# A change to a kernel

A Trainium2 kernel in raw Bass. Each change is traced through the code before it is run; then its result is given, and at the end why.

## The inputs

From the reference program:

~~~python
kernel_name = 'mk_sandwich_d1_jaxref_r8_8ca1ba'
_drawn_inputs = setup_inputs
def setup_inputs(seed: int=0):
    np.random.seed(seed)
    _w = jnp.asarray
    def _L0_attn_setup():
        import jax, jax.numpy as jnp
        import numpy as np
        key = jax.random.key(seed)
        k1, k2, k3, k4 = jax.random.split(key, 4)
        B, S, D_in, D_state, D_out = (8, 256, 128, 128, 128)
        x = jax.random.normal(k1, (B, S, D_in), dtype=jnp.float32)
        A = jax.random.uniform(k2, (D_state,), dtype=jnp.float32) * 0.1
        B_w = jax.random.uniform(k3, (D_state, D_in), dtype=jnp.float32, minval=-0.01, maxval=0.01)
        bound = 1.0 / np.sqrt(D_state)
        kw, kb = jax.random.split(k4)
        Wo = jax.random.uniform(kw, (D_out, D_state), dtype=jnp.float32, minval=-bound, maxval=bound)
        bo = jax.random.uniform(kb, (D_out,), dtype=jnp.float32, minval=-bound, maxval=bound)
        return {'x': x, 'A': A, 'B_w': B_w, 'Wo': Wo, 'bo': bo}
    _L0_attn_in = _L0_attn_setup()
    def _L0_ffn_setup():
        import jax, jax.numpy as jnp
        import numpy as np
        B, S, H = (2, 256, 128)
        E, I, K = (8, 512, 2)
        def _moe_forward(x, gate_w, wg, wu, wd):
            b, s, h = x.shape
            x_flat = x.reshape(-1, h)
            logits = x_flat @ gate_w.T
            top_v, top_i = jax.lax.top_k(logits, K)
            probs = jax.nn.softmax(top_v.astype(jnp.float32), axis=-1).astype(logits.dtype)
            one_hot = jax.nn.one_hot(top_i, E, dtype=probs.dtype)
            combine = jnp.einsum('tk,tke->et', probs, one_hot)
            def body(acc, ws):
                wge, wue, wde, we = ws
                hidden = jax.nn.silu(x_flat @ wge.T) * (x_flat @ wue.T)
                return (acc + we[:, None] * (hidden @ wde.T), None)
            out, _ = jax.lax.scan(body, jnp.zeros_like(x_flat), (wg, wu, wd, combine))
            return out.reshape(b, s, h)
        key = jax.random.key(seed)
        ks = jax.random.split(key, 5)
        scale_h = 1.0 / np.sqrt(H)
        scale_i = 1.0 / np.sqrt(I)
        x = jax.random.normal(ks[0], (B, S, H), dtype=jnp.float32)
        gate_w = jax.random.normal(ks[1], (E, H), dtype=jnp.float32) * scale_h
        wg = jax.random.normal(ks[2], (E, I, H), dtype=jnp.float32) * scale_h
        wu = jax.random.normal(ks[3], (E, I, H), dtype=jnp.float32) * scale_h
        wd = jax.random.normal(ks[4], (E, H, I), dtype=jnp.float32) * scale_i
        return {'x': x, 'gate_w': gate_w, 'wg': wg, 'wu': wu, 'wd': wd}
    _L0_ffn_in = _L0_ffn_setup()
    _d = {'L0_attn_x': _L0_attn_in['x'], 'L0_attn_A': _L0_attn_in['A'], 'L0_attn_B_w': _L0_attn_in['B_w'], 'L0_attn_Wo': _L0_attn_in['Wo'], 'L0_attn_bo': _L0_attn_in['bo'], 'L0_ffn_gate_w': _L0_ffn_in['gate_w'], 'L0_ffn_wg': _L0_ffn_in['wg'], 'L0_ffn_wu': _L0_ffn_in['wu'], 'L0_ffn_wd': _L0_ffn_in['wd']}
    _x0 = _d['L0_attn_x']
    _d['L0_attn_x'] = jax.random.normal(jax.random.fold_in(jax.random.key(seed), 1), (32, 256, 128), dtype=_x0.dtype)
    del _x0
    return _d
def setup_inputs(seed=0):
    import zlib
    import numpy as np
    out = dict(_drawn_inputs(seed))
    spreads = {}
    factors = {}
    for name, (base, spread) in spreads.items():
        noise = np.random.default_rng([zlib.crc32(name.encode()), seed]).standard_normal(out[name].shape)
        drawn = base * np.exp(spread * noise) if base else spread * noise
        out[name] = jnp.asarray(drawn.astype(out[name].dtype))
    for name, factor in factors.items():
        out[name] = (out[name] * factor).astype(out[name].dtype)
    return out
~~~

## The kernel

This version passes the check below. Parts that the changes do not touch are left out, as marked.

~~~python
from contextlib import ExitStack
import concourse.bass as bass
from concourse import mybir
F32 = mybir.dt.float32
F32R = mybir.dt.float32r
BF16 = mybir.dt.bfloat16
I32 = mybir.dt.int32
U32 = mybir.dt.uint32
ALU = mybir.AluOpType
ACT = mybir.ActivationFunctionType
AX = mybir.AxisListType
P = 128
EPS = 1e-5
def wait_for(eng, sem, value):
# ... lines 15 to 25 stand in the diff
        step(1, 1)
        lo = 2
    if lo < hi:
        with eng.Fori(lo // 2, hi // 2) as i:
            step(2 * i, 0)
            step(2 * i + 1, 1)
def build(nc, x, A, B_w, Wo, bo, gate_w, w_gate, w_up, w_down, out):
    NB, S, D = x.shape
    E, I, _ = w_gate.shape
    TPT = P // NB
    NT = S // TPT
    GT = 4
    NG = NT // GT
    NCH = 4
    GPC = NG // NCH
    IC = I // P
    NTOK = NT * P
# ... lines 43 to 48 stand in the diff
    x_sorted = nc.dram_tensor("x_sorted", [ROWS, D], F32, kind="Internal").ap()
    y_listed = nc.dram_tensor("y_listed", [MT * P, D], F32, kind="Internal").ap()
    ctx = ExitStack()
    with ctx:
        def sb(name, shape, dt=F32):
            return ctx.enter_context(nc.sbuf_tensor(name, shape, dt))
        def sem(name):
            return ctx.enter_context(nc.semaphore(name))
        ps = ctx.enter_context(nc.psum_tensor("ps", [P, 8, 512], F32))
        X = sb("X", [P, NT, D])
        H = sb("H", [P, NT, P])
# ... lines 60 to 64 left out
        ones_bf = sb("ones_bf", [P, P], BF16)
        ones_f = sb("ones_f", [P, P])
        below_f = sb("below_f", [E, E])
# ... lines 68 to 74 stand in the diff
        a_col = sb("a_col", [P, 1])
# ... lines 76 to 86 stand in the diff
        xeT_hi, xeT_lo = sb("xeT_hi", [P, 2, P], F32R), sb("xeT_lo", [P, 2, P], F32R)
        y_out = sb("y_out", [P, 2, D])
        xe = wstage[:, 0, :].rearrange("p (b d) -> p b d", b=XB)
        u_step = ps[:, 7, :]
        st = sb("st", [P, 2, GT, 6])
        mv = sb("mv", [P, 2, GT, 2])
        ve = sb("ve", [P, 2, GT])
        rs = sb("rs", [P, 2, GT])
# ... lines 95 to 108 left out
        pos = sb("pos", [P, 2, NT], I32)
        pos_w = sb("pos_w", [P, 2, 2, GT], I32)
        margin = sb("margin", [P, NT])
# ... lines 112 to 124 stand in the diff
        w_in = (w_in0, w_in1)
        pool_k, const_ok = sem("pool_k"), sem("const_ok")
        prep_t, prep_c = sem("prep_t"), sem("prep_c")
        w_t, w_hi_ok, w_lo_ok = sem("w_t"), sem("w_hi_ok"), sem("w_lo_ok")
        ln1_st, ln1_mv, ln1_ve, ln1_rs, ln1_x = (sem("ln1_" + n) for n in ("st", "mv", "ve", "rs", "x"))
        ln1_t, ln1_xT, bx_mm, bx_ok = sem("ln1_t"), sem("ln1_xT"), sem("bx_mm"), sem("bx_ok")
        u_ok, h_ok = sem("u_ok"), sem("h_ok")
        hs_ok, o_mm, o_st, o_mv, o_ve, o_rs, o_nm, o_n, x1_ok = (
            sem("o_" + n) for n in ("hs", "mm", "st", "mv", "ve", "rs", "nm", "n", "x1"))
        l2_st, l2_mv, l2_ve, l2_rs, l2_x, l2_t, l2_xT = (
            sem("l2_" + n) for n in ("st", "mv", "ve", "rs", "x", "t", "xT"))
# ... lines 136 to 158 stand in the diff
        def wg_parts(e):
            return [w[:, bass.ds(e * I, I)].rearrange("p (k i) -> p k i", k=IC) for w in (wg_hi, wg_lo)]
        def wu_parts(e):
            return [w[:, bass.ds(e * I, I)].rearrange("p (k i) -> p k i", k=IC) for w in (wu_hi, wu_lo)]
# ... lines 163 to 167 left out
        def _(sp):
            for c in range(NCH):
                for s in range(TPT):
                    sp.dma_start(X[s * NB:(s + 1) * NB, c * (NT // NCH):(c + 1) * (NT // NCH), :],
                                 x[:, c * (S // NCH) + s:(c + 1) * (S // NCH):TPT, :]).then_inc(x_in[c], 16)
                if c == 0:
                    sp.dma_start(small_w[:, 0, :], B_w).then_inc(small_in, 16)
                    sp.dma_start(small_w[:, 1, :], Wo).then_inc(small_in, 16)
# ... lines 176 to 181 stand in the diff
                    wait_for(sp, w_t, n - 1)
                    if which < 2:
                        src = w[bass.ds(e, 1), :, :].rearrange("a (k p) d -> p (a k) d", p=P)
                    else:
                        src = w[bass.ds(e, 1), :, :].rearrange("a d (k i) -> d (a k) i", i=P)
                    sp.dma_start(tiles4(wstage, u), src).then_inc(w_in[u], 16)
# ... lines 188 to 193 left out
            sp.wait_ge(w_t, NW)
            sp.wait_ge(tiles_ok, 1)
            sp.wait_ge(tailed, 16 * E)
            sp.wait_ge(fill_ok, 16 * E)
# ... lines 198 to 210 stand in the diff
                for b in range(XB):
                    load_rows(XB * i + b, b)
                    store_rows(XB * i + b - XB, b % 2)
            for b in range(XB):
                store_rows(MT - XB + b, b % 2)
            def store_out(g, u):
                sp.wait_ge(f_ok, g + 1)
                for s in range(TPT):
                    dst = out.rearrange("b (g t s) d -> g s b t d", t=GT, s=TPT)
                    sp.dma_start(dst[bass.ds(g, 1), s].rearrange("a b t d -> (a b) t d"),
                                 tiles4(tmp, u)[s * NB:(s + 1) * NB]).then_inc(out_ok[u], 16)
            in_pairs(sp, 0, NG, store_out)
            for u in range(2):
                sp.wait_ge(out_ok[u], 16 * TPT * NG // 2)
        @block.gpsimd
        def _(pool):
            pool.memset(ident[:], 0.0).then_inc(pool_k, 1)
            pool.memset(below[:], 0.0).then_inc(pool_k, 1)
            pool.memset(below_f[:], 0.0).then_inc(pool_k, 1)
            pool.memset(ones_bf[:], 1.0).then_inc(const_ok, 1)
# ... lines 231 to 236 stand in the diff
                               pattern=[[-1, P]], channel_multiplier=1).then_inc(const_ok, 1)
            pool.affine_select(out=below[:], in_=below[:], compare_op=ALU.is_ge, fill=1.0, base=0,
                               pattern=[[-1, P]], channel_multiplier=1).then_inc(const_ok, 1)
            pool.affine_select(out=below_f[:], in_=below_f[:], compare_op=ALU.is_ge, fill=1.0, base=0,
                               pattern=[[-1, E]], channel_multiplier=1).then_inc(const_ok, 1)
            iota = dict(allow_small_or_imprecise_dtypes=True)
            pool.iota(expert_id[:], [[0, GT], [1, E]], base=0, channel_multiplier=0, **iota).then_inc(const_ok, 1)
            pool.iota(expert_row[:], [[0, GT], [CAP, E]], base=0, channel_multiplier=0, **iota).then_inc(const_ok, 1)
            pool.iota(tile_no[:], [[1, MT]], base=0, channel_multiplier=0, **iota).then_inc(const_ok, 1)
# ... lines 246 to 252 stand in the diff
                def step(g, u):
                    pool.wait_ge(ready, g + 1)
                    pool.tensor_tensor(rs_[:, u, :], ve_[:, u, :], half[:], ALU.pow).then_inc(done, 1)
                return step
            in_pairs(pool, 0, NG, power(ve, rs, ln1_ve, ln1_rs))
            def route(g, u):
                pool.wait_ge(o_ve, g + 1)
                pool.tensor_tensor(rs[:, u, :], ve[:, u, :], half[:], ALU.pow).then_inc(o_rs, 1)
                pool.wait_ge(o_n, GT * g + GT)
                pool.tensor_tensor(X[:, bass.ds(GT * g, GT), :], X[:, bass.ds(GT * g, GT), :],
                                   tiles4(tmp, u), ALU.add).then_inc(x1_ok, 1)
# ... lines 264 to 266 left out
                pool.tensor_copy(pos[:, :, bass.ds(GT * g, GT)], pos_w[:, u, :, :]).then_inc(pos_kept, 1)
                for k in range(GT):
                    for c in range(2):
                        pool.indirect_dma_start(
                            out=x_sorted, out_offset=bass.IndirectOffsetOnAxis(
                                ap=pos_w[:, u, c, k:k + 1], axis=0),
                            in_=xh2[:, u, k * P:(k + 1) * P], in_offset=None,
                            bounds_check=ROWS - 1, oob_is_err=False).then_inc(scat[u], 16)
            in_pairs(pool, 0, NG, route)
            pool.wait_ge(tail_ok, 1)
            for e in range(E):
# ... lines 278 to 306 stand in the diff
            pe.transpose(ps[:, 0, 2 * P:2 * P + E], gate_in[:], ident[0:E, 0:E]).then_inc(prep_t, 1)
            pe.wait_ge(prep_c, 4)
            def bx_group(g, u):
# ... lines 310 to 316 left out
                pe.matmul(ps[:, 2 + u, :], BwT[:], tmp[:, u, :], start=True, stop=True).then_inc(bx_mm, 1)
# ... lines 318 to 329 left out
            def attend(g, u):
# ... lines 331 to 357 left out
                for k in range(GT - 1):
                    last = pe.matmul(rk[:, k + 1:GT, :], ones_bf[:],
                                     mem[:, u, k:k + 1, :].broadcast_to([P, GT - 1 - k, E]),
                                     start=False, stop=k == GT - 2)
                last.then_inc(rk_mm, 1)
            in_pairs(pe, 0, NG, attend)
            pe.wait_ge(ms_ok, NG)
# ... lines 365 to 376 stand in the diff
            def t_x(n, b, i):
                pe.wait_ge(xe_in[b], 16 * i + 16)
# ... lines 379 to 386 stand in the diff
                wait_for(pe, hid_ok, n - 1)
                for b, hi, lo in ((0, wg_hi, wg_lo), (2, wu_hi, wu_lo)):
                    acc = ps[:, b + u, :]
                    pe.matmul(acc, xeT_hi[:, u, :], hi[:, bass.ds(e * I, I)], start=True, stop=False)
                    pe.matmul(acc, xeT_hi[:, u, :], lo[:, bass.ds(e * I, I)], start=False, stop=False)
                    last = pe.matmul(acc, xeT_lo[:, u, :], hi[:, bass.ds(e * I, I)], start=False, stop=True)
                last.then_inc(gu_mm, 1)
# ... lines 394 to 400 left out
            def down(n, u, e):
                pe.wait_ge(hT_hi_ok, n + 1)
                pe.wait_ge(hT_lo_ok, n + 1)
                wait_for(pe, y_ok, n)
                for k in range(IC):
                    h, l = hT_hi[:, u, k * P:(k + 1) * P], hT_lo[:, u, k * P:(k + 1) * P]
                    pe.matmul(ps[:, 7, 0:2 * D], h, wd[:, bass.ds((e * IC + k) * 2 * D, 2 * D)],
                              start=k == 0, stop=False, skip_group_check=True)
# ... lines 409 to 438 stand in the diff
            act.activation(decay[:], a_col[:], ACT.Exp, scale=-1.0).then_inc(prep_c, 1)
            def bx_group(g, u):
                act.wait_ge(ln1_t, g + 1)
                wait_for(act, bx_mm, g - 1)
                act.copy(tmp[:, u, :], ps[:, u, :]).then_inc(ln1_xT, 1)
                act.wait_ge(bx_mm, g + 1)
                act.copy(H[:, bass.ds(GT * g, GT), :], tiles4(ps, 2 + u)).then_inc(bx_ok, 1)
            in_pairs(act, 0, NG, bx_group)
            for which, parts in enumerate((wg_parts, wu_parts, wd_parts)):
                def high(e, u, which=which, parts=parts):
                    act.wait_ge(w_t, which * E + e + 1)
                    act.copy(parts(e)[0], tiles4(ps, 4 + u)).then_inc(w_hi_ok, 1)
# ... lines 451 to 458 left out
            def attend(g, u):
# ... lines 460 to 464 left out
                for k in range(GT):
                    act.activation(tmp[:, u, k * P:(k + 1) * P], ps[:, 4 + u, k * P:(k + 1) * P], ACT.Identity,
                                   bias=nmr[:, u, k:k + 1], scale=rs[:, u, k:k + 1]).then_inc(o_n, 1)
# ... lines 468 to 494 left out
            with act.Fori(2, MT // 2) as i:
                for u in range(2):
                    n = 2 * i + u
                    xe_high(n, u)
                    hT_high(n - 2, u)
# ... lines 500 to 505 stand in the diff
            dve.tensor_scalar(a_col[:], a_col[:], 10.0, None, ALU.min).then_inc(prep_c, 1)
            dve.wait_ge(prep_t, 1)
            dve.tensor_copy(BwT[:], ps[:, 0, 0:P]).then_inc(prep_c, 1)
            dve.tensor_copy(WoT[:], ps[:, 0, P:2 * P]).then_inc(prep_c, 1)
            dve.tensor_copy(gateT[:], ps[:, 0, 2 * P:2 * P + E]).then_inc(prep_c, 1)
# ... lines 511 to 517 stand in the diff
                dve.tensor_scalar(ve_[:, u, :], mv_[:, u, :, 1], EPS, None, ALU.add).then_inc(s_ve, 1)
            def ln1(g, u):
                wait_for(dve, ln1_rs, g - 1)
                stats(lambda k: X[:, bass.ds(GT * g + k, 1), :], g, st, mv, ve, u, ln1_st, ln1_mv, ln1_ve)
                dve.wait_ge(ln1_rs, g + 1)
                wait_for(dve, ln1_t, g - 1)
                for k in range(GT):
                    dve.tensor_scalar(xT[:, u, k * P:(k + 1) * P], X[:, bass.ds(GT * g + k, 1), :],
                                      mv[:, u, k, 0:1], rs[:, u, k:k + 1],
                                      ALU.subtract, ALU.mult).then_inc(ln1_x, 1)
            for c in range(NCH):
                dve.wait_ge(x_in[c], 16 * TPT)
# ... lines 530 to 551 left out
            def attend(g, u):
# ... lines 553 to 555 left out
                dve.scalar_tensor_tensor(out=nmr[:, u, :], in0=mv[:, u, :, 0], scalar=-1.0, in1=rs[:, u, :],
                                         op0=ALU.mult, op1=ALU.mult).then_inc(o_nm, 1)
# ... lines 558 to 562 left out
                for k in range(GT):
                    dve.tensor_scalar(xh2[:, u, k * P:(k + 1) * P], X[:, bass.ds(GT * g + k, 1), :],
                                      mv2[:, u, k, 0:1], rs2[:, u, k:k + 1],
                                      ALU.subtract, ALU.mult).then_inc(l2_x, 1)
# ... lines 567 to 576 stand in the diff
                                  ALU.subtract).then_inc(mx_ok, 1)
                dve.wait_ge(mi_ok, GT * g + GT)
# ... lines 579 to 583 left out
                dve.tensor_tensor(mem[:, u, :, :], oh[:, u, 0, :, :], oh[:, u, 1, :, :], ALU.add).then_inc(mem_ok, 1)
                dve.wait_ge(mem_ok, g + 1)
                dve.tensor_reduce(gsum[:, u, :], mem[:, u, :, :].rearrange("p k e -> p e k"), AX.X,
                                  ALU.add).then_inc(gs_ok, 1)
# ... lines 588 to 590 left out
                dve.tensor_tensor(msum[:, u, :], gsum[:, u, :], msum[:, 1 - u, :], ALU.add).then_inc(ms_ok, 1)
                dve.wait_ge(rk_mm, g + 1)
                dve.tensor_tensor(rank[:, u, :, :], ps[:, 6 + u, 0:GT * E].rearrange("p (k e) -> p k e", k=GT),
                                  expert_row[:], ALU.add).then_inc(rk_ok, 1)
                dve.wait_ge(rk_ok, g + 1)
                for c in range(2):
                    dve.tensor_tensor(sel[:, u, c, :, :], oh[:, u, c, :, :], rank[:, u, :, :],
                                      ALU.mult).then_inc(sel_ok, 1)
                dve.wait_ge(sel_ok, 2 * g + 2)
# ... lines 600 to 666 stand in the diff
                dve.tensor_tensor(xeT_lo[:, u, :], ps[:, 6, 0:P], xeT_hi[:, u, :].bitcast(F32),
                                  ALU.subtract).then_inc(xe_lo, 1)
            def hidden(n, u):
                dve.wait_ge(silu_ok, n + 1)
                wait_for(dve, hT_t, n - 1)
                dve.tensor_tensor(hid[:, u, :], tmp[:, u, :], ps[:, 2 + u, :], ALU.mult).then_inc(hid_ok, 1)
            def hT_low(n, u):
                dve.wait_ge(hT_hi_ok, n + 1)
                wait_for(dve, y_mm, n - 1)
                dve.tensor_tensor(hT_lo[:, u, :], ps[:, 4 + u, :], hT_hi[:, u, :].bitcast(F32),
                                  ALU.subtract).then_inc(hT_lo_ok, 1)
# ... lines 678 to 700 left out
            hT_low(MT - 2, 0)
            y_copy(MT - 3, 1, MT // 2 - 2)
# ... lines 703 to 732 stand in the diff
            in_pairs(dve, 0, NG, finish)
_INS = ['L0_attn_x', 'L0_attn_A', 'L0_attn_B_w', 'L0_attn_Wo', 'L0_attn_bo', 'L0_ffn_gate_w',
# ... lines 735 to 752 left out
~~~

## The check

Each version is built for the chip and then run in the instruction-level simulator with its race detector on. The run must end, and the outputs must be finite and agree with the reference within bounds. A version can fail by a data race, a semaphore race, a deadlock, NaN or inf, wrong values, a read of memory that it has not written, or a refusal by the build. The simulator fills memory that was never written with NaN and refuses most reads of bytes that still belong to an earlier tile. The race detector takes semaphore waits and drains, with what follows from them, as order. Queue order serves between TensorE's matmuls and transposes, except in the row-tile case below; on another engine it does not order a compute instruction's write after an earlier compute instruction's read, whatever the distance. It also counts as data races, when nothing orders them, two engines on one PSUM bank and 32-partition quadrant, reads included; two matmuls from different row tiles of one tiling mode into one bank and quadrant; and two Pool instructions in which different Q7 cores both read or both write the same 16 partitions, the cores being counted from each operand's start partition. A wait on an engine's compute instruction covers its earlier compute instructions. Most reads of SBUF or PSUM bytes last written under another tensor's name are refused, padding included.

## Change 1, to the kernel above

~~~diff
--- before.py
+++ after.py
@@ -15,11 +15,14 @@
     if isinstance(value, int) and value <= 0:
         return
     eng.wait_ge(sem, value)
-def wait_apart(eng, settled, sem, value):
-    if not isinstance(value, int):
-        eng.lower_val(value)
+def wait_apart(eng, settled, *waits):
+    waits = [w for w in waits if not isinstance(w[1], int) or w[1] > 0]
+    for _, value in waits:
+        if not isinstance(value, int):
+            eng.lower_val(value)
     eng.wait_ge(settled, 1)
-    eng.wait_ge(sem, value)
+    for sem, value in waits:
+        eng.wait_ge(sem, value)
 def in_pairs(eng, lo, hi, step):
     if lo == 0:
         step(0, 0)
@@ -43,6 +46,7 @@
     CAP = NTOK + P
     MT = 2 * NTOK // P + E
     XB = 4
+    TPE = CAP // P
     SPARE = E * CAP
     ROWS = SPARE + E * P
     assert D == P and NB * TPT == P and NG % 2 == 0 and MT % XB == 0 and XB % 2 == 0 and I == GT * P
@@ -68,7 +72,8 @@
         half = sb("half", [P, GT])
         expert_id = sb("expert_id", [P, GT, E])
         expert_row = sb("expert_row", [P, GT, E])
-        tile_no = sb("tile_no", [E, MT])
+        tile_no = sb("tile_no", [P, MT])
+        eighths = sb("eighths", [1, MT // XB, XB])
         ecol = sb("ecol", [E, 2])
         tail_row = sb("tail_row", [P, E])
         decay = sb("decay", [P, 1])
@@ -76,11 +81,11 @@
         bo_row = sb("bo_row", [1, D])
         BwT, WoT = sb("BwT", [P, P]), sb("WoT", [P, P])
         gateT = sb("gateT", [P, E])
-        small_w = sb("small_w", [P, 2, P])
         gate_in = sb("gate_in", [E, P])
         wstage = sb("wstage", [P, 2, 512])
         xT = sb("xT", [P, 2, 512])
         tmp = sb("tmp", [P, 2, 512])
+        small_w = tmp[:, 1, 0:2 * P].rearrange("p (a i) -> p a i", a=2)
         xh2 = sb("xh2", [P, 2, 512])
         hid = sb("hid", [P, 2, 512])
         hT_hi, hT_lo = sb("hT_hi", [P, 2, 512], F32R), sb("hT_lo", [P, 2, 512], F32R)
@@ -112,13 +117,26 @@
         th = sb("th", [P, NT])
         prob = sb("prob", [P, 2, NT])
         tail = sb("tail", [P, E], I32)
-        cnt = sb("cnt", [E, 8])
-        cnt_i = sb("cnt_i", [E, 2], I32)
-        tb = sb("tb", [E, 4, MT])
-        tiles = sb("tiles", [1, 2, MT], I32)
+        tiles_of = sb("tiles_of", [P, E])
+        tiles_e = sb("tiles_e", [E, 1])
+        tiles_i = sb("tiles_i", [E, 1], I32)
+        level = sb("level", [E, TPE])
+        level_at = sb("level_at", [TPE, 1])
+        total = sb("total", [1, 3])
+        la, lb, lc, ld = (hid[0:n, h // 2, MT * (h % 2):MT * (h % 2) + MT] for h, n in enumerate((TPE, E, E, 1)))
+        rows = sb("rows", [1, MT], I32)
+        experts = sb("experts", [1, MT // XB], I32)
+        pk = sb("pk", [1, 2, MT // XB])
+        place_i = sb("place_i", [P, 2 * NT], I32)
+        place_t, place_e, place_n = (sb("place_" + n, [P, 2 * NT]) for n in ("t", "e", "n"))
+        pos_y = sb("pos_y", [P, 2, NT], I32)
+        last_i = sb("last_i", [P, NG], I32)
+        ratio = sb("ratio", [P, NT])
+        fst = sb("fst", [P, 2, GT, 6])
+        fmv = sb("fmv", [P, NT, 2])
+        fa, fb, fv = sb("fa", [P, NT]), sb("fb", [P, NT]), sb("fv", [P, NT])
+        halves = sb("halves", [P, NT])
         tail_i = sb("tail_i", [P, E], I32)
-        shift = sb("shift", [P, E])
-        pos_f, pos_y, pos_t = sb("pos_f", [P, 2 * NT]), sb("pos_y", [P, 2 * NT]), sb("pos_t", [P, 2 * NT])
         zero = sb("zero", [P, D])
         x_in = [sem(f"x_in{c}") for c in range(NCH)]
         small_in, w_in0, w_in1 = sem("small_in"), sem("w_in0"), sem("w_in1")
@@ -136,23 +154,25 @@
         lg_mm, lg_ok, mx_ok, mi_ok, oh_ok, mem_ok, gs_ok, ms_ok = (
             sem(n) for n in ("lg_mm", "lg_ok", "mx_ok", "mi_ok", "oh_ok", "mem_ok", "gs_ok", "ms_ok"))
         rk_mm, rk_ok, sel_ok, pos_ok = (sem(n) for n in ("rk_mm", "rk_ok", "sel_ok", "pos_ok"))
+        y_zero = sem("y_zero")
         pos_kept, pos_back = sem("pos_kept"), sem("pos_back")
         scat = [sem("scat0"), sem("scat1")]
-        yp, tl, ypos_ok = sem("yp"), sem("tl"), sem("ypos_ok")
+        tl, pl, wide = sem("tl"), sem("pl"), sem("wide")
         fill_ok = sem("fill_ok")
-        c_mm, c_ok, t_ok = sem("c_mm"), sem("c_ok"), sem("t_ok")
-        tiles_mm, tiles_ok, tail_ok, tailed = sem("tiles_mm"), sem("tiles_ok"), sem("tail_ok"), sem("tailed")
+        c_mm, l_ok = sem("c_mm"), sem("l_ok")
+        l_mm, tiles_ok, tail_ok, tailed = sem("l_mm"), sem("tiles_ok"), sem("tail_ok"), sem("tailed")
         xe_in = [sem(f"xe_in{b}") for b in range(XB)]
         xe_t, xe_hi, xe_lo = sem("xe_t"), sem("xe_hi"), sem("xe_lo")
         gu_mm, silu_ok, hid_ok, hT_t, hT_hi_ok, hT_lo_ok = (
             sem(n) for n in ("gu_mm", "silu_ok", "hid_ok", "hT_t", "hT_hi_ok", "hT_lo_ok"))
         y_mm, y_ok = sem("y_mm"), sem("y_ok")
         y_st = [sem("y_st0"), sem("y_st1")]
-        th_ok, pr_ok = sem("th_ok"), sem("pr_ok")
+        th_ok, pr_r, pr_ok = sem("th_ok"), sem("pr_r"), sem("pr_ok")
         gath = [sem("gath0"), sem("gath1")]
-        f_a, f_b, f_st, f_mv, f_ve, f_rs, f_n, f_ok = (
-            sem("f_" + n) for n in ("a", "b", "st", "mv", "ve", "rs", "n", "ok"))
+        mix_a, mixed = sem("mix_a"), sem("mixed")
+        f_st, f_mv, f_s, f_rs, f_n, f_ok = (sem("f_" + n) for n in ("st", "mv", "s", "rs", "n", "ok"))
         out_ok = [sem("out_ok0"), sem("out_ok1")]
+        CONSTANTS = 15 + XB
         NW = 3 * E
         def tiles4(buf, u):
             return buf[:, u, :].rearrange("p (k d) -> p k d", k=GT)
@@ -176,6 +196,11 @@
                     sp.dma_start(gate_in[:], gate_w).then_inc(small_in, 16)
                     sp.dma_start(bo_row[:], bo.rearrange("(a d) -> a d", a=1)).then_inc(small_in, 16)
                     sp.dma_start(a_col[:], A.rearrange("(d a) -> d a", a=1)).then_inc(small_in, 16)
+            sp.wait_ge(const_ok, CONSTANTS)
+            for k in range(MT // E):
+                sp.dma_start(y_listed[k * E * P:(k + 1) * E * P, :].rearrange("(a p) d -> p a d", p=P),
+                             zero[:].rearrange("p (a d) -> p a d", a=1).broadcast_to([P, E, D])
+                             ).then_inc(y_zero, 16)
             for which, w in enumerate((w_gate, w_up, w_down)):
                 def load(e, u, which=which, w=w):
                     n = which * E + e
@@ -198,13 +223,14 @@
             for u in range(2):
                 sp.wait_ge(scat[u], 16 * 2 * GT * NG // 2)
             def rows_of(n):
-                return sp.value_load(tiles[0:1, 0, bass.ds(n, 1)], min_val=0, max_val=ROWS - P)
+                return sp.value_load(rows[0:1, bass.ds(n, 1)], min_val=0, max_val=ROWS - P)
             def load_rows(n, b):
                 wait_for(sp, xe_t, n - XB + 1)
                 sp.dma_start(xe[:, b, :], x_sorted[bass.ds(rows_of(n), P), :]).then_inc(xe_in[b], 16)
             def store_rows(n, u):
                 sp.wait_ge(y_ok, n + 1)
                 sp.dma_start(y_listed[bass.ds(n * P, P), :], y_out[:, u, :]).then_inc(y_st[u], 16)
+            sp.wait_ge(y_zero, 16 * (MT // E))
             for b in range(XB):
                 load_rows(b, b)
             with sp.Fori(1, MT // XB) as i:
@@ -231,6 +257,7 @@
             pool.memset(ones_f[:], 1.0).then_inc(const_ok, 1)
             pool.memset(half[:], -0.5).then_inc(const_ok, 1)
             pool.memset(zero[:], 0.0).then_inc(const_ok, 1)
+            pool.memset(halves[:], -0.5).then_inc(const_ok, 1)
             pool.memset(msum[:], 0.0).then_inc(const_ok, 1)
             pool.wait_ge(pool_k, 3)
             pool.affine_select(out=ident[:], in_=ident[:], compare_op=ALU.not_equal, fill=1.0, base=0,
@@ -246,7 +273,9 @@
             pool.iota(ecol[:, 0:1], [[0, 1]], base=0, channel_multiplier=1, **iota).then_inc(const_ok, 1)
             pool.iota(ecol[:, 1:2], [[0, 1]], base=0, channel_multiplier=CAP, **iota).then_inc(const_ok, 1)
             pool.iota(tail_row[:], [[CAP, E]], base=0, channel_multiplier=1, **iota).then_inc(const_ok, 1)
-            pool.wait_ge(const_ok, 14)
+            for b in range(XB):
+                pool.memset(eighths[:, :, b], 8.0 ** b).then_inc(const_ok, 1)
+            pool.wait_ge(const_ok, CONSTANTS)
             for k in range(E):
                 pool.dma_start(x_sorted[SPARE + k * P:SPARE + (k + 1) * P, :], zero[:]).then_inc(fill_ok, 16)
             def power(ve_, rs_, ready, done):
@@ -278,29 +307,83 @@
                 pool.indirect_dma_start(
                     out=x_sorted, out_offset=bass.IndirectOffsetOnAxis(ap=tail[:, e:e + 1], axis=0),
                     in_=zero[:], in_offset=None, bounds_check=ROWS - 1, oob_is_err=False).then_inc(tailed, 16)
+            steps = [0]
+            def chained(ins):
+                steps[0] += 1
+                ins.then_inc(pl, 1)
+                pool.wait_ge(pl, steps[0])
+            va, vb = xT[:, 0, 0:2 * NT], xT[:, 0, 2 * NT:4 * NT]
+            flat = pos[:].rearrange("p c t -> p (c t)")
+            pool.wait_ge(pos_kept, NG)
             for u in range(2):
-                pool.wait_ge(y_st[u], 16 * MT // 2)
                 pool.wait_ge(scat[u], 16 * 2 * GT * NG // 2)
-            pool.wait_ge(ypos_ok, 1)
+            pool.wait_ge(wide, 1)
+            chained(pool.tensor_scalar(place_i[:], flat, 1.0 / P, (P - 1) / (2.0 * P), ALU.mult, ALU.subtract))
+            chained(pool.tensor_copy(place_t[:], place_i[:]))
+            chained(pool.memset(place_e[:], 0.0))
+            for e in range(1, E):
+                chained(pool.tensor_scalar(va, place_t[:], float(e * TPE), None, ALU.is_ge))
+                chained(pool.tensor_tensor(place_e[:], place_e[:], va, ALU.add))
+            chained(pool.tensor_scalar(va, place_e[:], float(TPE), None, ALU.mult))
+            chained(pool.tensor_tensor(vb, place_t[:], va, ALU.subtract))
+            chained(pool.memset(place_n[:], 0.0))
+            for e in range(E):
+                chained(pool.tensor_scalar(va, place_e[:], float(e), None, ALU.is_gt))
+                chained(pool.tensor_tensor(va, va, vb, ALU.add))
+                chained(pool.tensor_scalar(va, va, tiles_of[:, e:e + 1], None, ALU.min))
+                chained(pool.tensor_tensor(place_n[:], place_n[:], va, ALU.add))
+            chained(pool.partition_all_reduce(place_e[:], place_n[:], P, bass.bass_isa.ReduceOp.max))
+            width = 2 * NT
+            while width > NG:
+                if width == 2 * NT:
+                    one, two = place_e[:, 0:NT], place_e[:, NT:2 * NT]
+                else:
+                    one, two = (place_e[:, 0:width].rearrange("p (n h) -> p n h", h=2)[:, :, h] for h in range(2))
+                width //= 2
+                chained(pool.tensor_tensor(va[:, 0:width], two, one, ALU.subtract))
+                chained(pool.tensor_scalar(va[:, 0:width], va[:, 0:width], 0.0, None, ALU.max))
+                chained(pool.tensor_tensor(vb[:, 0:width], va[:, 0:width], one, ALU.add))
+                chained(pool.tensor_copy(place_e[:, 0:width], vb[:, 0:width]))
+            chained(pool.tensor_scalar(last_i[:], place_e[:, 0:NG], 0.5, 0.25, ALU.mult, ALU.subtract))
+            chained(pool.tensor_tensor(place_n[:], place_n[:], place_t[:], ALU.subtract))
+            chained(pool.tensor_scalar(place_n[:], place_n[:], float(P), None, ALU.mult))
+            chained(pool.tensor_copy(place_i[:], place_n[:]))
+            chained(pool.tensor_tensor(pos_y[:].rearrange("p c t -> p (c t)"), place_i[:], flat, ALU.add))
+            pool.wait_ge(pr_ok, 3)
             def gather(g, u):
-                wait_for(pool, f_b, GT * (g - 1))
-                if not isinstance(g, int):
-                    pool.wait_ge(gath[u], 8 * 2 * GT * (g - u))
-                pool.tensor_copy(pos_w[:, u, :, :], pos[:, :, bass.ds(GT * g, GT)]).then_inc(pos_back, 1)
-                wait_apart(pool, const_ok, pos_back, g + 1)
-                for k in range(GT):
-                    for c, buf in enumerate((xh2, hid)):
+                half_last = pool.value_load(last_i[0:1, bass.ds(g, 1)], min_val=0, max_val=MT // 2 - 1)
+                wait_apart(pool, const_ok, (y_st[0], half_last * 16 + 16), (y_st[1], half_last * 16 + 16),
+                           (gath[u], 0 if isinstance(g, int) else 8 * 2 * GT * (g - u)), (mixed, g - 1))
+                pool.tensor_copy(pos_w[:, u, :, :], pos_y[:, :, bass.ds(GT * g, GT)]).then_inc(pos_back, 1)
+                wait_apart(pool, const_ok, (pos_back, g + 1))
+                for k in range(GT):
+                    for c, buf in enumerate((xh2, xT)):
                         pool.indirect_dma_start(
                             out=buf[:, u, k * P:(k + 1) * P], out_offset=None, in_=y_listed,
-                            in_offset=bass.IndirectOffsetOnAxis(
-                                ap=pos_w[:, u, c, k:k + 1], axis=0),
+                            in_offset=bass.IndirectOffsetOnAxis(ap=pos_w[:, u, c, k:k + 1], axis=0),
                             bounds_check=MT * P - 1, oob_is_err=False).then_inc(gath[u], 16)
-                pool.wait_ge(f_ve, g + 1)
-                pool.tensor_tensor(rs[:, u, :], ve[:, u, :], half[:], ALU.pow).then_inc(f_rs, 1)
-            in_pairs(pool, 0, NG, gather)
+            def mix(g, u):
+                pool.wait_ge(gath[u], 16 * 2 * GT if isinstance(g, int) else 8 * 2 * GT * (g - u) + 16 * 2 * GT)
+                pool.tensor_tensor(tiles4(xT, u), tiles4(xT, u),
+                                   ratio[:, bass.ds(GT * g, GT)].rearrange("p (k a) -> p k a", a=1)
+                                   .broadcast_to([P, GT, D]), ALU.mult).then_inc(mix_a, 1)
+                pool.wait_ge(mix_a, g + 1)
+                pool.tensor_tensor(H[:, bass.ds(GT * g, GT), :], tiles4(xT, u), tiles4(xh2, u),
+                                   ALU.add).then_inc(mixed, 1)
+            gather(0, 0)
+            gather(1, 1)
+            mix(0, 0)
+            with pool.Fori(1, NG // 2) as i:
+                gather(2 * i, 0)
+                mix(2 * i - 1, 1)
+                gather(2 * i + 1, 1)
+                mix(2 * i, 0)
+            mix(NG - 1, 1)
+            pool.wait_ge(f_s, 3)
+            pool.tensor_tensor(fv[:], fv[:], halves[:], ALU.pow).then_inc(f_rs, 1)
         @block.tensor
         def _(pe):
-            pe.wait_ge(const_ok, 14)
+            pe.wait_ge(const_ok, CONSTANTS)
             pe.wait_ge(small_in, 16 * 5)
             pe.transpose(ps[:, 0, 0:P], small_w[:, 0, :], ident[:])
             pe.transpose(ps[:, 0, P:2 * P], small_w[:, 1, :], ident[:])
@@ -365,12 +448,16 @@
             pe.wait_ge(rk_ok, NG)
             pe.matmul(ps[0:E, 0, 0:1], msum[:, 1, :], ones_bf[:, 0:1], start=True, stop=True)
             pe.matmul(ps[:, 0, E:2 * E], ones_bf[:], msum[:, 1, :], start=True, stop=True).then_inc(c_mm, 1)
-            pe.wait_ge(c_ok, 1)
-            pe.matmul(ps[0:E, 1, 0:1], below_f[:], cnt[:, 1:2], start=True, stop=True)
-            pe.matmul(ps[0:E, 1, 1:2], ones_f[0:E, 0:E], cnt[:, 1:2], start=True, stop=True).then_inc(c_mm, 1)
-            pe.wait_ge(t_ok, 1)
-            pe.matmul(ps[0:1, 2, 0:MT], ones_f[0:E, 0:1], tb[:, 2, :], start=True, stop=True)
-            pe.matmul(ps[0:1, 3, 0:MT], ones_f[0:E, 0:1], tb[:, 3, :], start=True, stop=True).then_inc(tiles_mm, 1)
+            pe.wait_ge(l_ok, 2)
+            pe.matmul(ps[0:TPE, 1, 0:1], level[:], ones_f[0:E, 0:1], start=True, stop=True)
+            pe.matmul(ps[0:1, 1, 2:3], ones_f[0:E, 0:1], tiles_e[:], start=True, stop=True).then_inc(l_mm, 1)
+            pe.wait_ge(l_ok, 3)
+            pe.matmul(ps[0:E, 2, 0:MT], ones_f[0:TPE, 0:E], la[:], start=True, stop=True).then_inc(l_mm, 1)
+            pe.wait_ge(l_ok, 5)
+            pe.matmul(ps[0:E, 3, 0:MT], ones_f[0:E, 0:E], lb[:], start=True, stop=False)
+            pe.matmul(ps[0:E, 3, 0:MT], below_f[:], lc[:], start=False, stop=True).then_inc(l_mm, 1)
+            pe.wait_ge(l_ok, 6)
+            pe.matmul(ps[0:1, 1, 4:4 + MT], ones_f[0:E, 0:1], la[0:E, :], start=True, stop=True).then_inc(l_mm, 1)
             pe.wait_ge(tiles_ok, 1)
             pe.wait_ge(w_lo_ok, NW)
             pe.wait_ge(w_hi_ok, NW)
@@ -379,8 +466,10 @@
                 wait_for(pe, xe_hi, n)
                 wait_for(pe, xe_lo, n)
                 pe.transpose(ps[:, 6, 0:P], xe[:, b, :], ident[:]).then_inc(xe_t, 1)
-            def expert_of(n):
-                return pe.value_load(tiles[0:1, 1, bass.ds(n, 1)], min_val=0, max_val=E - 1)
+            def experts_of(i):
+                packed = pe.value_load(experts[0:1, bass.ds(i, 1)], min_val=0, max_val=E ** (2 * XB - 1) - 1)
+                return [(packed // E ** j) % E for j in range(2 * XB - 1)]
+            assert E == 8
             def gate_up(n, u, e):
                 pe.wait_ge(xe_hi, n + 1)
                 pe.wait_ge(xe_lo, n + 1)
@@ -409,30 +498,32 @@
                     last = pe.matmul(ps[:, 7, 0:D], l, wd[:, bass.ds((e * IC + k) * 2 * D, D)],
                                      start=False, stop=k == IC - 1, skip_group_check=True)
                 last.then_inc(y_mm, 1)
+            first = experts_of(0)
             t_x(0, 0, 0)
-            gate_up(0, 0, expert_of(0))
+            gate_up(0, 0, first[3])
             t_x(1, 1, 0)
-            gate_up(1, 1, expert_of(1))
+            gate_up(1, 1, first[4])
             t_x(2, 2, 0)
             t_h(0, 0)
-            gate_up(2, 0, expert_of(2))
+            gate_up(2, 0, first[5])
             t_x(3, 3, 0)
             t_h(1, 1)
-            down(0, 0, expert_of(0))
-            gate_up(3, 1, expert_of(3))
+            down(0, 0, first[3])
+            gate_up(3, 1, first[6])
             with pe.Fori(1, MT // XB) as i:
+                listed = experts_of(i)
                 for b in range(XB):
                     n = XB * i + b
-                    now, before = expert_of(n), expert_of(n - 3)
                     t_x(n, b, i)
                     t_h(n - 2, b % 2)
-                    down(n - 3, 1 - b % 2, before)
-                    gate_up(n, b % 2, now)
+                    down(n - 3, 1 - b % 2, listed[b])
+                    gate_up(n, b % 2, listed[b + 3])
+            final = experts_of(MT // XB - 1)
             t_h(MT - 2, 0)
-            down(MT - 3, 1, expert_of(MT - 3))
+            down(MT - 3, 1, final[4])
             t_h(MT - 1, 1)
-            down(MT - 2, 0, expert_of(MT - 2))
-            down(MT - 1, 1, expert_of(MT - 1))
+            down(MT - 2, 0, final[5])
+            down(MT - 1, 1, final[6])
         @block.scalar
         def _(act):
             act.wait_ge(prep_c, 4)
@@ -500,6 +591,15 @@
                     silu(n, u)
             hT_high(MT - 2, 0)
             hT_high(MT - 1, 1)
+            act.wait_ge(f_s, 5)
+            def finish(g, u):
+                if not isinstance(g, int):
+                    act.wait_ge(out_ok[u], 8 * TPT * (g - u))
+                for k in range(GT):
+                    act.activation(tmp[:, u, k * P:(k + 1) * P], H[:, bass.ds(GT * g + k, 1), :], ACT.Identity,
+                                   bias=fb[:, bass.ds(GT * g + k, 1)],
+                                   scale=fa[:, bass.ds(GT * g + k, 1)]).then_inc(f_n, 1)
+            in_pairs(act, 0, NG, finish)
         @block.vector
         def _(dve):
             dve.wait_ge(small_in, 16 * 5)
@@ -511,7 +611,7 @@
             def stats(src, g, st_, mv_, ve_, u, s_st, s_mv, s_ve):
                 for k in range(GT):
                     dve.bn_stats(st_[:, u, k, :], src(k)).then_inc(s_st, 1)
-                wait_apart(dve, const_ok, s_st, GT * g + GT)
+                wait_apart(dve, const_ok, (s_st, GT * g + GT))
                 for k in range(GT):
                     dve.bn_aggr(mv_[:, u, k, :], st_[:, u, k, :]).then_inc(s_mv, 1)
                 dve.wait_ge(s_mv, GT * g + GT)
@@ -567,10 +667,10 @@
                 dve.wait_ge(lg_mm, g + 1)
                 dve.tensor_copy(lg[:, u, :, :], ps[:, 2 + u, 0:GT * E].rearrange("p (k e) -> p k e", k=GT)
                                 ).then_inc(lg_ok, 1)
-                wait_apart(dve, const_ok, lg_ok, g + 1)
+                wait_apart(dve, const_ok, (lg_ok, g + 1))
                 for k in range(GT):
                     dve.max(out=mx[:, u, k, :], in_=lg[:, u, k, :]).then_inc(mx_ok, 1)
-                wait_apart(dve, const_ok, mx_ok, (GT + 1) * g + GT)
+                wait_apart(dve, const_ok, (mx_ok, (GT + 1) * g + GT))
                 for k in range(GT):
                     dve.max_index(mi[:, u, k, :], mx[:, u, k, :], lg[:, u, k, :]).then_inc(mi_ok, 1)
                 dve.tensor_tensor(margin[:, bass.ds(GT * g, GT)], mx[:, u, :, 0], mx[:, u, :, 1],
@@ -600,67 +700,58 @@
                 wait_for(dve, pos_kept, g - 1)
                 with nc.allow_low_precision(reason="whole numbers below 2^24"):
                     dve.tensor_reduce(pos_w[:, u, :, :], sel[:, u, :, :, :], AX.X, ALU.add).then_inc(pos_ok, 1)
-            dve.wait_ge(const_ok, 14)
+            dve.wait_ge(const_ok, CONSTANTS)
             in_pairs(dve, 0, NG, attend)
+            steps = [0]
+            def chained(ins):
+                steps[0] += 1
+                ins.then_inc(tl, 1)
+                dve.wait_ge(tl, steps[0])
             dve.wait_ge(c_mm, 1)
-            cs = sem("cs")
-            dve.tensor_scalar(cnt_i[:, 0:1], ps[0:E, 0, 0:1], float(P - 1), None, ALU.add).then_inc(cs, 1)
             dve.tensor_tensor(tail[:], ps[:, 0, E:2 * E], tail_row[:], ALU.add).then_inc(tail_ok, 1)
-            dve.tensor_scalar(tail_i[:], ps[:, 0, E:2 * E], float(P - 1), None, ALU.add).then_inc(tl, 1)
-            dve.wait_ge(tl, 1)
-            dve.tensor_single_scalar(tail_i[:], tail_i[:], 7, ALU.arith_shift_right).then_inc(tl, 1)
-            dve.wait_ge(tl, 2)
-            dve.tensor_scalar(shift[:], tail_i[:], float(P), -float(CAP), ALU.mult, ALU.add).then_inc(tl, 1)
-            dve.wait_ge(cs, 1)
-            dve.tensor_single_scalar(cnt_i[:, 1:2], cnt_i[:, 0:1], 7, ALU.arith_shift_right).then_inc(cs, 1)
-            dve.wait_ge(cs, 2)
-            dve.tensor_copy(cnt[:, 1:2], cnt_i[:, 1:2]).then_inc(c_ok, 1)
-            dve.wait_ge(c_ok, 1)
-            dve.wait_ge(c_mm, 2)
-            dve.tensor_copy(cnt[:, 2:3], ps[0:E, 1, 0:1]).then_inc(cs, 1)
-            dve.tensor_tensor(cnt[:, 3:4], ps[0:E, 1, 0:1], cnt[:, 1:2], ALU.add).then_inc(cs, 1)
-            dve.tensor_copy(cnt[:, 6:7], ps[0:E, 1, 1:2]).then_inc(cs, 1)
-            dve.wait_ge(cs, 5)
-            dve.scalar_tensor_tensor(out=cnt[:, 4:5], in0=cnt[:, 2:3], scalar=-float(P), in1=ecol[:, 1:2],
-                                     op0=ALU.mult, op1=ALU.add).then_inc(cs, 1)
-            dve.tensor_scalar(cnt[:, 5:6], cnt[:, 6:7], -float(P), float(SPARE), ALU.mult, ALU.add
-                              ).then_inc(cs, 1)
-            dve.tensor_scalar(tb[:, 0, :], tile_no[:], cnt[:, 2:3], None, ALU.is_ge).then_inc(cs, 1)
-            dve.wait_ge(cs, 8)
-            dve.scalar_tensor_tensor(out=tb[:, 1, :], in0=tile_no[:], scalar=cnt[:, 3:4], in1=tb[:, 0, :],
-                                     op0=ALU.is_lt, op1=ALU.mult).then_inc(cs, 1)
-            dve.tensor_scalar(tb[:, 2, :], tile_no[:], float(P), cnt[:, 4:5], ALU.mult, ALU.add).then_inc(cs, 1)
-            dve.wait_ge(cs, 10)
-            dve.tensor_tensor(tb[:, 2, :], tb[:, 2, :], tb[:, 1, :], ALU.mult).then_inc(cs, 1)
-            dve.tensor_scalar(tb[:, 3, :], tb[:, 1, :], ecol[:, 0:1], None, ALU.mult).then_inc(cs, 1)
-            dve.tensor_scalar(tb[0:1, 0, :], tile_no[0:1, :], cnt[0:1, 6:7], None, ALU.is_ge).then_inc(cs, 1)
-            dve.wait_ge(cs, 13)
-            dve.tensor_scalar(tb[0:1, 1, :], tile_no[0:1, :], float(P), cnt[0:1, 5:6], ALU.mult,
-                              ALU.add).then_inc(cs, 1)
-            dve.wait_ge(cs, 14)
-            dve.tensor_tensor(tb[0:1, 1, :], tb[0:1, 1, :], tb[0:1, 0, :], ALU.mult).then_inc(cs, 1)
-            dve.wait_ge(cs, 15)
-            dve.tensor_tensor(tb[0:1, 2, :], tb[0:1, 2, :], tb[0:1, 1, :], ALU.add).then_inc(t_ok, 1)
-            dve.wait_ge(tiles_mm, 1)
-            dve.tensor_copy(tiles[:, 0, :], ps[0:1, 2, 0:MT]).then_inc(cs, 1)
-            dve.wait_ge(cs, 16)
-            dve.tensor_copy(tiles[:, 1, :], ps[0:1, 3, 0:MT]).then_inc(tiles_ok, 1)
+            chained(dve.tensor_scalar(tiles_i[:], ps[0:E, 0, 0:1], float(P - 1), None, ALU.add))
+            chained(dve.tensor_single_scalar(tiles_i[:], tiles_i[:], 7, ALU.arith_shift_right))
+            dve.tensor_copy(tiles_e[:], tiles_i[:]).then_inc(l_ok, 1)
+            dve.wait_ge(l_ok, 1)
+            dve.tensor_scalar(level[:], tile_no[0:E, 0:TPE], tiles_e[:, 0:1], None, ALU.min).then_inc(l_ok, 1)
+            chained(dve.tensor_scalar(tail_i[:], ps[:, 0, E:2 * E], float(P - 1), None, ALU.add))
+            chained(dve.tensor_single_scalar(tail_i[:], tail_i[:], 7, ALU.arith_shift_right))
+            dve.tensor_copy(tiles_of[:], tail_i[:]).then_inc(wide, 1)
+            dve.wait_ge(l_mm, 1)
+            chained(dve.tensor_copy(total[:, 0:1], ps[0:1, 1, 2:3]))
+            chained(dve.tensor_copy(level_at[:], ps[0:TPE, 1, 0:1]))
+            dve.tensor_scalar(la[:], tile_no[0:TPE, :], level_at[:, 0:1], None, ALU.is_ge).then_inc(l_ok, 1)
+            dve.wait_ge(l_mm, 2)
+            dve.tensor_scalar(lb[:], ps[0:E, 2, 0:MT], -1.0, tiles_e[:, 0:1], ALU.add, ALU.min).then_inc(l_ok, 1)
+            dve.tensor_scalar(lc[:], ps[0:E, 2, 0:MT], -1.0, tiles_e[:, 0:1], ALU.add, ALU.is_lt).then_inc(l_ok, 1)
+            chained(dve.tensor_scalar(ld[:], ps[0:1, 2, 0:MT], float(P), -float(P), ALU.mult, ALU.add))
+            dve.wait_ge(l_mm, 3)
+            dve.tensor_tensor(la[0:E, :], ps[0:E, 3, 0:MT], tile_no[0:E, :], ALU.is_le).then_inc(l_ok, 1)
+            chained(dve.tensor_scalar(total[:, 1:2], total[:, 0:1], -float(P), float(SPARE), ALU.mult, ALU.add))
+            chained(dve.tensor_scalar(lb[0:1, :], tile_no[0:1, :], float(P), total[:, 1:2], ALU.mult, ALU.add))
+            chained(dve.tensor_scalar(lc[0:1, :], tile_no[0:1, :], total[:, 0:1], None, ALU.is_lt))
+            chained(dve.tensor_tensor(ld[:], ld[:], lb[0:1, :], ALU.subtract))
+            dve.wait_ge(l_mm, 4)
+            chained(dve.tensor_scalar(la[0:1, :], ps[0:1, 1, 4:4 + MT], -1.0, None, ALU.add))
+            chained(dve.scalar_tensor_tensor(out=ld[:], in0=la[0:1, :], scalar=float(CAP), in1=ld[:],
+                                             op0=ALU.mult, op1=ALU.add))
+            chained(dve.tensor_tensor(ld[:], ld[:], lc[0:1, :], ALU.mult))
+            chained(dve.tensor_tensor(rows[:], ld[:], lb[0:1, :], ALU.add))
+            four = la[0:1, :].rearrange("p (i b) -> p i b", b=XB)
+            chained(dve.tensor_tensor(ld[:].rearrange("p (i b) -> p i b", b=XB), four, eighths[:], ALU.mult))
+            chained(dve.tensor_reduce(pk[:, 0, :], ld[:].rearrange("p (i b) -> p i b", b=XB), AX.X, ALU.add))
+            chained(dve.tensor_tensor(pk[:, 1, :], pk[:, 0, :], four[:, :, 0], ALU.subtract))
+            chained(dve.tensor_scalar(pk[:, 1, :], pk[:, 1, :], 1.0 / E, None, ALU.mult))
+            chained(dve.tensor_scalar(pk[:, 0, :], pk[:, 0, :], float(E ** 3), None, ALU.mult))
+            chained(dve.tensor_copy(experts[:, 0:1], pk[:, 0, 0:1]))
+            dve.tensor_tensor(experts[:, 1:], pk[:, 0, 1:], pk[:, 1, 0:MT // XB - 1], ALU.add).then_inc(tiles_ok, 1)
             dve.wait_ge(th_ok, 1)
             dve.tensor_scalar(prob[:, 0, :], th[:], 0.5, 0.5, ALU.mult, ALU.add).then_inc(pr_ok, 1)
             dve.tensor_scalar(prob[:, 1, :], th[:], -0.5, 0.5, ALU.mult, ALU.add).then_inc(pr_ok, 1)
-            dve.wait_ge(pos_kept, NG)
-            dve.tensor_copy(pos_f[:], pos[:].rearrange("p c t -> p (c t)")).then_inc(yp, 1)
-            dve.wait_ge(yp, 1)
-            dve.wait_ge(tl, 3)
-            dve.tensor_copy(pos_y[:], pos_f[:]).then_inc(yp, 1)
-            for e in range(1, E):
-                dve.wait_ge(yp, 2 * e)
-                dve.tensor_scalar(pos_t[:], pos_f[:], float(e * CAP), shift[:, e - 1:e], ALU.is_ge,
-                                  ALU.mult).then_inc(yp, 1)
-                dve.wait_ge(yp, 2 * e + 1)
-                dve.tensor_tensor(pos_y[:], pos_y[:], pos_t[:], ALU.add).then_inc(yp, 1)
-            dve.wait_ge(yp, 2 * E)
-            dve.tensor_copy(pos[:].rearrange("p c t -> p (c t)"), pos_y[:]).then_inc(ypos_ok, 1)
+            dve.wait_ge(pr_ok, 2)
+            dve.reciprocal(ratio[:], prob[:, 0, :]).then_inc(pr_r, 1)
+            dve.wait_ge(pr_r, 1)
+            dve.tensor_tensor(ratio[:], ratio[:], prob[:, 1, :], ALU.mult).then_inc(pr_ok, 1)
             def xe_low(n, u):
                 dve.wait_ge(xe_hi, n + 1)
                 wait_for(dve, gu_mm, n - 1)
@@ -703,30 +794,27 @@
             hT_low(MT - 1, 1)
             y_copy(MT - 2, 0, MT // 2 - 1)
             y_copy(MT - 1, 1, MT // 2 - 1)
-            dve.wait_ge(pr_ok, 2)
+            def final_stats(g, u):
+                dve.wait_ge(mixed, g + 1)
+                wait_for(dve, f_mv, GT * (g - 1))
+                for k in range(GT):
+                    dve.bn_stats(fst[:, u, k, :], H[:, bass.ds(GT * g + k, 1), :]).then_inc(f_st, 1)
+                wait_apart(dve, const_ok, (f_st, GT * g + GT))
+                for k in range(GT):
+                    dve.bn_aggr(fmv[:, bass.ds(GT * g + k, 1), :], fst[:, u, k, :]).then_inc(f_mv, 1)
+            in_pairs(dve, 0, NG, final_stats)
+            dve.wait_ge(f_mv, GT * NG)
+            dve.tensor_tensor(fa[:], prob[:, 0, :], prob[:, 0, :], ALU.mult).then_inc(f_s, 1)
+            dve.wait_ge(f_s, 1)
+            dve.tensor_tensor(fv[:], fa[:], fmv[:, :, 1], ALU.mult).then_inc(f_s, 1)
+            dve.wait_ge(f_s, 2)
+            dve.tensor_scalar(fv[:], fv[:], EPS, None, ALU.add).then_inc(f_s, 1)
+            dve.wait_ge(f_rs, 1)
+            dve.tensor_tensor(fa[:], prob[:, 0, :], fv[:], ALU.mult).then_inc(f_s, 1)
+            dve.wait_ge(f_s, 4)
+            dve.scalar_tensor_tensor(out=fb[:], in0=fmv[:, :, 0], scalar=-1.0, in1=fa[:],
+                                     op0=ALU.mult, op1=ALU.mult).then_inc(f_s, 1)
             def finish(g, u):
-                if isinstance(g, int):
-                    dve.wait_ge(gath[u], 16 * 2 * GT)
-                else:
-                    dve.wait_ge(gath[u], 8 * 2 * GT * (g - u) + 16 * 2 * GT)
-                    dve.wait_ge(out_ok[u], 8 * TPT * (g - u))
-                for k in range(GT):
-                    c = slice(k * P, (k + 1) * P)
-                    dve.tensor_scalar(tmp[:, u, c], xh2[:, u, c], prob[:, 0, bass.ds(GT * g + k, 1)], None,
-                                      ALU.mult).then_inc(f_a, 1)
-                dve.wait_ge(f_a, GT * g + GT)
-                for k in range(GT):
-                    c = slice(k * P, (k + 1) * P)
-                    dve.scalar_tensor_tensor(out=tmp[:, u, c], in0=hid[:, u, c],
-                                             scalar=prob[:, 1, bass.ds(GT * g + k, 1)], in1=tmp[:, u, c],
-                                             op0=ALU.mult, op1=ALU.add).then_inc(f_b, 1)
-                dve.wait_ge(f_b, GT * g + GT)
-                stats(lambda k: tmp[:, u, k * P:(k + 1) * P], g, st, mv, ve, u, f_st, f_mv, f_ve)
-                dve.wait_ge(f_rs, g + 1)
-                for k in range(GT):
-                    c = slice(k * P, (k + 1) * P)
-                    dve.tensor_scalar(tmp[:, u, c], tmp[:, u, c], mv[:, u, k, 0:1], rs[:, u, k:k + 1],
-                                      ALU.subtract, ALU.mult).then_inc(f_n, 1)
                 dve.wait_ge(f_n, GT * g + GT)
                 dve.tensor_tensor(tiles4(tmp, u), tiles4(tmp, u), X[:, bass.ds(GT * g, GT), :],
                                   ALU.add).then_inc(f_ok, 1)
~~~

### Trace

1. The diff in order.
- `wait_apart` takes several waits and drops integers ≤ 0.
- Buffers: `tile_no` grows to [P, MT]; `eighths`, `halves`, level, total, place, `last_i`, `ratio` and final-statistics buffers are added. `small_w` becomes part of `tmp[:, 1]`; `la..ld` lie in `hid`.
- SP zeroes `y_listed` (`y_zero`) and reads `rows`.
- Pool: extra constants, a `pl` chain giving `pos_y` and `last_i`, early `gather` into `xh2`/`xT`, and `mix` into `H`.
- PE: level matmuls in banks 1 to 3, and packed experts.
- ACT: `finish`. DVE: the level chain, packing, `ratio`, `final_stats`, `fa`/`fb`.

2. Constants: NT=64, NG=16, E=8, MT=136, CAP=8320, TPE=65, SPARE=66560. Does `CONSTANTS = 15 + XB` = 19 match? Memsets `ones_bf`, `ones_f`, `half`, `zero`, `halves`, `msum` give 6, selects 3, iotas 6, `eighths` 4. The sum is 19.

3. `small_w` inside `tmp`: ACT's first `tmp` write follows `act.wait_ge(prep_c, 4)`. DVE increments that after `prep_t`, which PE raises on its third transpose, after both reads of `small_w`. The name remains `tmp`. Closed.

4. Zeroing: 17 DMAs of 1024 rows give 17408 = MT*P rows. SP waits for `y_zero` 272, the full total, before any `store_rows`. Closed.

5. Level chain. `l_ok` runs: `tiles_e` 1, `level` 2, `la` 3, `lb` 4, `lc` 5, `la[0:E]` 6. PE waits 2, 3, 5, 6 in step. Can `la[0:E]` be rewritten while PE reads the old `la`? DVE first waits `l_mm` 3, past that matmul. `la[0:1]` is rewritten after `l_mm` 4, and `lb[0:1]`, `lc[0:1]` after `l_mm` 3. DVE reads bank 1 before raising `l_ok` 3, and PE returns to it after 6. The two bank-3 matmuls form one group, start then accumulate. Closed.

6. Values: `rows` for m < total is 128L - lb + expert*CAP + lb = expert*8320 + 128L. A spare tile gets SPARE + 128*(m - total). The counts sum to 16384, so total ≥ 128 and at most 8 tiles are spare, ending within ROWS. `pk[:, 0]` holds four base-8 digits; scaled by 512 and joined with three previous digits it stays below 8^7 = 2097152, exact in fp32. At i=1, b=0, `listed[0]` is tile 1, which is n-3, and `listed[3]` is tile 4. At i=33, `final[4..6]` are tiles 133 to 135. Closed.

7. Pool placement: `place_i` is k + (r - 63.5)/128, within 0.497 of k, so nearest rounding gives k; the Trainium skill does not say which rounding the conversion uses. Every chained instruction is followed by its own `pl` wait, which meets the rule in "GPSIMD Engine Reference" that consecutive Pool instructions are no barrier between cores. The width goes 128, 64, 32, 16, giving one maximum per group. `va` and `vb` lie in `xT`; `wide` follows `c_mm`, and PE completes its attend reads before that.

8. Early gather: tile n is stored with `y_st[n % 2]` at count 16*(n//2 + 1). The gather waits for both at `half_last * 16 + 16`, covering tiles through 2*half_last+1. The body of `y_copy` is left out, so its wait before reusing `y_out` is not printed; no finding rests on it. Rows of later tiles are stored meanwhile, at other addresses.

9. Reuse of gather buffers: `gather(g, u)` waits for `gath[u]` 64*(g-u) and `mixed` g-1. At g=2 these are 128 and 1, meaning gather 0 landed and mix 0 finished. At g=15, u=1 they are 896 and 14, so mix 13 is done. That wait precedes issue of the eight DMAs of gather 15, which lift `gath[1]` from 896 to 1024. Closed.

10. Does `mix` wait for its own gather? The line is `pool.wait_ge(gath[u], 16 * 2 * GT if isinstance(g, int) else 8 * 2 * GT * (g - u) + 16 * 2 * GT)`. For mix(0,0), g is an integer and the threshold is 128: right. In the loop, i=1, mix(1,1) waits 64*0+128 = 128 and mix(2,0) waits 256. At i=4, mix(7,1) waits 64*6+128 = 512, four gathers. At i=7, mix(13,1) waits 896 and mix(14,0) waits 1024 on `gath[0]`. All match.

11. The trailing call is `mix(NG - 1, 1)`. NG is the Python integer 16, so g=15 takes the integer branch and waits for `gath[1]` ≥ 128. Gather 15 completes only at 1024, while 896 was already reached before it was issued. The wait is passed at once.

12. Does another edge cover gather 15? After `gather(2 * i + 1, 1)` at i=7, Pool runs mix(14,0), which waits only for `gath[0]` and its own `mix_a`. The waits before gather 15 cannot cover it. "DMA: Bandwidth & Descriptors" states that transfers spread over engines are ordered only by the full completion count, so neither issuing them from Pool nor mix 14's wait on the other semaphore orders gather 15. The first multiply reads and writes `xT[:, 1, :]`, and the add reads `xh2[:, 1, :]`, both destinations of DMAs possibly in flight. Nothing later repairs the order.

13. Remaining places. `prob[:, 0]` is at least 0.5 because the top-two margin is nonnegative, so `ratio` is finite. `pr_ok` reaches 3 before mixing. `fa` = p0*rs and `fb` = -mean*fa match the old normalisation. `f_s` runs 1 to 3, Pool raises `f_rs`, then 4 and 5 release ACT. ACT waits for `out_ok[u]` 32*(g-u) from g=2 on, and the trailing DVE add waits for `f_n`. No cycle appears.

14. The unordered pair between gather 15's writes and mix 15's accesses exists on every schedule, whatever the DMA timing. Stale last-group values would be its consequence, but the race detector should report the missing edge first. The forecast is a data race on `xT[:, 1]` or `xh2[:, 1]`.

Verdict before the run: it fails with a data race (chance of passing: 3 in 100).

### Result

The version failed with a data race.

~~~text
RaceCondition: Single-core race (core 0)
READ(xT) without proper synchronization with prior op WRITE(xT) that updates gath1 to 928, but this READ only waited on gath1 >= 896. The prior op is SDMA packets on SWDGE queue 0 (qPoolDynamic) engines 0,1,2,3,4,5,6,7,8,9,10,11,12,13,14,15 (#265 on engine 0).
Prior Instruction I-1055 :  PL DMACopy out=[dt.float32@xT_set+512:[[1024, 128], [1, 128]]] in=[dt.float32@y_listed_set:[[128, 17408], [1, 128]], dt.int32@pos_w_set+12:[[16, 128], [1, 1]], R[Pool_val_17407_1053]] queue=qPoolDynamic mode=Copy oob_is_err=False cce_op=AluOpType.bypass single_packet=False ant_dge_precooked=False  update:S[gath1]+=16
Current Instruction I-1091 :  PL TensorTensor wait:S[gath1]>=128 out=[dt.float32@xT_set+512:[[1024, 128], [1, 512]]] in=[dt.float32@xT_set+512:[[1024, 128], [1, 512]], dt.float32@ratio_set+60:[[64, 128], [1, 4], [0, 128]]] op=AluOpType.mult  update:S[mix_a]++1
~~~

## Trying a fix

Step 11 found this fault. I-1091 is the multiply of `mix(NG - 1, 1)`, whose own wait is `gath1` ≥ 128; the proven 896 comes from before gather 15, and I-1055, raising `gath1` to 928, is one of its DMAs. The repair must supply 1024.

~~~diff
--- before.py
+++ after.py
@@ -364,5 +364,5 @@
                             bounds_check=MT * P - 1, oob_is_err=False).then_inc(gath[u], 16)
             def mix(g, u):
-                pool.wait_ge(gath[u], 16 * 2 * GT if isinstance(g, int) else 8 * 2 * GT * (g - u) + 16 * 2 * GT)
+                pool.wait_ge(gath[u], 8 * 2 * GT * (g - u) + 16 * 2 * GT)
                 pool.tensor_tensor(tiles4(xT, u), tiles4(xT, u),
                                    ratio[:, bass.ds(GT * g, GT)].rearrange("p (k a) -> p k a", a=1)
~~~

The one formula gives 128 for mix 0, leaves the loop's thresholds as they were, and gives 64*14 + 128 = 1024 for mix 15, the full total of eight gathers. Both `xT` and `xh2` are then covered. All eight DMAs are issued before that wait, so it cannot deadlock. The remaining risk is a fault hidden until now in `final_stats`, `finish` or the output values; by the trace those waits and scalings hold, so a pass is likely. Chance of passing: 88 in 100.

The patched version passed the check.

The pass confirms that the one changed wait was the fault, and that no second fault lay behind it for this check; the patched version was not run on a chip. It is a cure: mix 15 now waits for its own data. No order beyond the need is added, since every other call keeps its threshold, and nothing of the change is given up. The printed code shows no other place to mend.

## Why change 1 failed

The deciding rule is in the skill page "DMA: Bandwidth & Descriptors": issue from one queue does not order completion, and only the full semaphore count means that the data has landed. Before the change, the same integer branch stood in DVE's `finish`, which `in_pairs` calls with the integers 0 and 1 alone, where it is right. By that rule a chip is exposed too: the multiply can take bytes that the gather has not yet written (not run).

The trace in hindsight. The forecast before the run was right. Steps 10 to 12 decided it, and they hold. The result names `xT`, one of the two buffers in step 14; the same wait also left `xh2` uncovered, which the message does not name. Step 7 relied on nearest rounding and step 8 left open the wait in the unprinted `y_copy` body. The race report settled neither; the patched version left both as they were and passed, which supports them in the simulator only. Step 8 was wrong to say that no finding rests on the `y_copy` wait. All stores of one parity share `y_st[u]`, so its claim that the gather's two waits cover the tiles needs each such store to have landed before the next one is issued. Otherwise the later store's increments could fill the count, and the wait that would prevent this is in the left-out lines.

To carry over. When a pipelined loop is peeled, evaluate each wait for the trailing call as well as the first: an `isinstance(g, int)` branch written for the first trips also catches the last, and a cumulative DMA semaphore then passes on old counts.
